# A change to a kernel

A Trainium2 kernel in raw Bass. Each change is traced through the code before it is run; then its result is given, and at the end why.

## The inputs

From the reference program:

~~~python
kernel_name = 'mk_macaron_d4_jaxref_r8_2a4abe'
~~~

The reference program's inputs, by name, type and shape:

~~~text
L0_attn_w: float32 [16, 256, 128]
L0_attn_Wq: float32 [128, 128]
L0_attn_Wk: float32 [128, 128]
L0_attn_Wv: float32 [128, 128]
L0_attn_Wr: float32 [128, 128]
L0_attn_u_bias: float32 [16, 8]
L0_attn_v_bias: float32 [16, 8]
L0_ffn_bn_gamma: float32 [128]
L0_ffn_bn_beta: float32 [128]
L0_ffn_w_q: float32 [2048, 128]
L0_ffn_keys_p: float32 [8, 32, 2, 128]
L0_ffn_down: float32 [8192, 128]
L0_ffn_up: float32 [8192, 128]
L1_attn_W_qkv: float32 [384, 128]
L1_attn_W_o: float32 [128, 128]
L1_ffn_wqkv: float32 [2, 128, 1536]
L1_ffn_q_scale: float32 [2, 64]
L1_ffn_k_scale: float32 [2, 64]
L1_ffn_wo: float32 [2, 512, 128]
L1_ffn_ln_g: float32 [2, 128]
L1_ffn_ln_b: float32 [2, 128]
L1_ffn_w1: float32 [2, 128, 682]
L1_ffn_b1: float32 [2, 682]
L1_ffn_w2: float32 [2, 341, 128]
L1_ffn_b2: float32 [2, 128]
L2_attn_W_q: float32 [128, 128]
L2_attn_W_k: float32 [128, 128]
L2_attn_W_v: float32 [128, 128]
L2_attn_b_q: float32 [128]
L2_attn_b_k: float32 [128]
L2_attn_b_v: float32 [128]
L2_ffn_router_w: float32 [128, 64]
L2_ffn_gate_w: float32 [64, 128, 64]
L2_ffn_up_w: float32 [64, 128, 64]
L2_ffn_down_w: float32 [64, 64, 128]
L2_ffn_shared_gate_w: float32 [128, 64]
L2_ffn_shared_up_w: float32 [128, 64]
L2_ffn_shared_down_w: float32 [64, 128]
L3_attn_latent_queries: float32 [1, 64, 16, 8]
L3_attn_W_k: float32 [128, 128]
L3_attn_W_v: float32 [128, 128]
L3_attn_W_g: float32 [1024, 128]
L3_attn_W_p: float32 [128, 128]
L3_ffn_w_gate: int32 [384, 128]
L3_ffn_w_up: int32 [384, 128]
L3_ffn_w_down: int32 [128, 384]
~~~

## The kernel

This version passes the check below. Parts that the changes do not touch are left out, as marked.

~~~python
from contextlib import ExitStack
import numpy as np
import concourse.bass as bass
from concourse import mybir
F32 = mybir.dt.float32
I32 = mybir.dt.int32
U32 = mybir.dt.uint32
ALU = mybir.AluOpType
ACT = mybir.ActivationFunctionType
AX = mybir.AxisListType.X
ds = bass.ds
P = 128
D = 128
NB = 16
L = 256
# ... lines 16 to 55 left out
    turn = np.zeros((D, 2, L))
# ... lines 57 to 79 left out
    half = np.arange(0, 64, 2, dtype=f)
    inv = (1.0 / 10000.0 ** (half / f(64))).astype(f).astype(np.float64)
    base = ((half + 0.4 * 64) / (1.4 * 64)).astype(np.float64)
# ... lines 83 to 105 left out
    return eng.dma_start(dst, src, allow_slow_non_contiguous=True).then_inc(sem, 16)
# ... lines 107 to 110 left out
        turned = ph.ps("turned", [P, NBLK, BLK])
        loaded = [ph.sem(f"loaded{q}") for q in range(4)]
        turned_up = ph.sem("turned_up")
        rows = x.rearrange("b (u p) c -> p (b u) c", p=P)
# ... lines 115 to 139 left out
        rows = ph.sb("rows", [P, NT, D])
        turned = ph.ps("turned", [P, NBLK, BLK])
# ... lines 142 to 175 left out
        at = [slice(s * BLK, (s + 1) * BLK) for s in range(NBLK)]
# ... lines 177 to 180 left out
        src = hs if learned else X
# ... lines 182 to 242 left out
    scale = D ** -0.5
# ... lines 244 to 247 left out
        S, E = ph.sb("S", [P, 2, L]), ph.sb("E", [P, 2, L])
        ET = ph.sb("ET", [P, 2, 2, P])
        least, total, share = (ph.sb(n, [P, 2]) for n in ("least", "total", "share"))
# ... lines 251 to 254 left out
        SC, TU = ph.ps("SC", [P, 2, 512]), ph.ps("TU", [P, 2, 512])
# ... lines 256 to 258 left out
        sm = {n: ph.sem(n) for n in names}
# ... lines 260 to 320 left out
                    dve.tensor_copy(xs[:, :], XN[:, seq]).then_inc(sm["staged"], 1)
# ... lines 322 to 349 left out
def head_attention(nc, tag, kind, R, XN, A, W, ident):
    nh, width, strip, ostrip, scale = HEADS[kind], WIDTH[kind], STRIP, OUT_STRIP[kind], SCALE[kind]
# ... lines 352 to 356 left out
    keys = (lambda t: L) if kind == "rel" else (lambda t: P * (t + 1))
# ... lines 358 to 361 left out
    with Phase(nc, tag) as ph:
# ... lines 363 to 365 left out
        S, E = ph.sb("S", [P, RS, L]), ph.sb("E", [P, RE, L])
        ET = ph.sb("ET", [P, RT, 2, P])
        least, total, share = (ph.sb(n, [P, 2 * NU]) for n in ("least", "total", "share"))
        oT = ph.sb("oT", [P, GO, L])
        PJ = ph.ps("PJ", [P, 2, 512])
        SC = ph.ps("SC", [P, NSC, 512])
        TU = ph.ps("TU", [P, NTU, 512])
        OT = ph.ps("OT", [P, 2, 512])
        wq, wk, wv = (ph.sb(n, [P, VW]) for n in ("wq", "wk", "wv"))
        wo = ph.sb("wo", [P, GO, D])
# ... lines 376 to 380 left out
            qk, rest1, rest2 = (ph.sb(n, [P, 2, L]) for n in ("qk", "rest1", "rest2"))
            part = ph.sb("part", [P, 3, 2, L], BF)
# ... lines 383 to 385 left out
        if kind == "rel":
            qv = ph.sb("qv", [P, 2, L])
            TP = ph.ps("TP", [P, 512])
            ub, vb = ph.sb("ub", [P, 1]), ph.sb("vb", [P, 1])
            wr = ph.sb("wr", [P, nh, 2, P])
            turn = ph.sb("turn", [P, 2, L])
# ... lines 392 to 409 left out
        sm = {n: ph.sem(n) for n in names}
# ... lines 411 to 429 left out
        with nc.Block() as block:
# ... lines 431 to 490 left out
                def stage(q):
                    if not isinstance(q, int) or q > 0:
                        pool.wait_ge(sm["v_made"], q)
                        pool.sem_inc(sm["passed"], 1)
                    pool.tensor_copy(xs[:, :], XN[:, ds(q * L, L)]).then_inc(sm["staged"], 1)
# ... lines 496 to 501 left out
                def split(q):
                    n = 5 * q
                    pool.wait_ge(sm["qk_ready"], q + 1)
                    if not isinstance(q, int) or q > 0:
                        pool.wait_ge(sm["spread_made"], G * q)
                    pool.sem_inc(sm["passed"], 1)
                    pool.tensor_copy(part[:, 0, :, :], qk[:, :, :]).then_inc(sm["split"], 1)
                    pool.wait_ge(sm["split"], n + 1)
                    pool.tensor_tensor(rest1[:, :, :], qk[:, :, :], part[:, 0, :, :], ALU.subtract).then_inc(sm["split"], 1)
                    pool.wait_ge(sm["split"], n + 2)
                    pool.sem_inc(sm["passed"], 1)
                    pool.tensor_copy(part[:, 1, :, :], rest1[:, :, :]).then_inc(sm["split"], 1)
                    pool.wait_ge(sm["split"], n + 3)
                    pool.tensor_tensor(rest2[:, :, :], rest1[:, :, :], part[:, 1, :, :], ALU.subtract).then_inc(sm["split"], 1)
                    pool.wait_ge(sm["split"], n + 4)
                    pool.sem_inc(sm["passed"], 1)
                    pool.tensor_copy(part[:, 2, :, :], rest2[:, :, :]).then_inc(sm["split"], 1)
# ... lines 519 to 523 left out
                        pool.tensor_tensor(qk[:, :, :], parts[:, 0, :, :], parts[:, 1, :, :], ALU.add).then_inc(sm["qk_ready"], 1)
# ... lines 525 to 547 left out
                def body(g, j):
                    if kind == "rel":
                        rel_step(g, j)
                    prepare(*ahead(g, j))
# ... lines 552 to 698 left out
                def body(g, j):
                    if kind == "rel" and j % 2 == 0:
                        make_a(j // 2 + 1, 2 * nh * g)
                    score(g, j)
                    if j >= turn_lag:
                        turn_up(g, j - turn_lag)
                    if j >= value_lag:
                        value(g, j - value_lag)
                    prepare(*ahead(g, j))
                    if j >= NU:
                        epilogue(*behind(g, j))
# ... lines 710 to 719 left out
            def _(act):
# ... lines 721 to 752 left out
                def raise_up(g, j):
# ... lines 754 to 758 left out
                    act.activation(E[:, j % RE, 0:nk], S[:, j % RS, 0:nk], ACT.Exp, bias=least[:, at:at + 1],
                                   scale=-1.0, accum_out=total[:, at:at + 1]).then_inc(sm["exped"], 1)
                def share_out(g, j):
                    n, nk, at = units(g, j), keys(j % 2), j % (2 * NU)
                    act.wait_ge(sm["summed"], n + 1)
                    act.activation(E[:, j % RE, 0:nk], E[:, j % RE, 0:nk], ACT.Copy,
                                   scale=share[:, at:at + 1]).then_inc(sm["shared"], 1)
# ... lines 766 to 772 left out
                def body(g, j):
                    prepare(*ahead(g, j))
                    if j % NU == NU // 2 + value_lag:
                        copy_output(2 * g + j // NU, 0)
                    if j >= NU and j % NU == value_lag:
                        copy_output(2 * g + j // NU - 1, 1)
                    if j >= exp_lag:
                        raise_up(g, j - exp_lag)
                    if kind == "win":
                        if j >= share_lag:
                            share_out(g, j - share_lag)
                    elif j >= turn_lag:
                        copy_turned(g, j - turn_lag)
                steps(act, prepare, body)
            @block.vector
            def _(dve):
                dve.sem_inc(sm["added"], 1)
# ... lines 790 to 794 left out
                def stage(q):
                    dve.tensor_copy(xs[0:64, :], XN[0:64, ds(q * L, L)])
                    dve.tensor_copy(xs[64:P, 1:L], XN[64:P, ds(q * L, L - 1)]).then_inc(sm["staged"], 1)
                def split(q, n):
                    if n == 0:
                        dve.wait_ge(sm["qk_ready"], q + 1)
                        if not isinstance(q, int) or q > 0:
                            dve.wait_ge(sm["spread_made"], G * q)
                    else:
                        dve.wait_ge(sm["split"], 5 * q + n)
                    whole, rest = (qk, rest1, rest2)[n // 2], (rest1, rest2, None)[n // 2]
                    if n % 2 == 0:
                        dve.tensor_copy(part[:, n // 2, :, :], whole[:, :, :]).then_inc(sm["split"], 1)
                    else:
                        dve.tensor_tensor(rest[:, :, :], whole[:, :, :], part[:, n // 2, :, :], ALU.subtract).then_inc(sm["split"], 1)
                def prepare(q, parity, s):
                    later = not isinstance(q, int) or q > 0
                    if small and s == 14:
                        dve.wait_ge(sm["projected"], q + 1)
                        if kind == "rel":
                            src = PJ[:, 0, :]
                            dve.tensor_scalar(qv[:, parity, :], src[:, 0:L], vb[:, 0:1], None, ALU.add)
                            dve.tensor_scalar(qk[:, 0, :], src[:, 0:L], ub[:, 0:1], None, ALU.add)
                            dve.tensor_copy(qk[:, 1, :], src[:, L:2 * L]).then_inc(sm["qk_ready"], 1)
# ... lines 819 to 851 left out
                        dve.tensor_tensor(R[:, ds(e * L, L)], PJ[:, 0, 0:L], R[:, ds(e * L, L)], ALU.add).then_inc(sm["added"], 1)
# ... lines 853 to 858 left out
                def shift(g, j):
                    n, t = units(g, j), j % 2
                    nk = keys(t)
                    if kind == "rel":
                        dve.wait_ge(sm["bd_ready"], n + 1)
                        add = bd[:, t, :]
                    else:
                        dve.wait_ge(sm["scored"], n + 1)
                        add = mask[:, t, 0:nk]
                    if j >= RS:
                        dve.wait_ge(sm["exped"], n - RS + 1)
                    dve.sem_inc(sm["passed"], 1)
# ... lines 871 to 873 left out
                def copy_turned(g, j):
                    n, nk = units(g, j), keys(j % 2)
                    dve.wait_ge(sm["turned"], n + 1)
                    if j >= RT:
                        dve.wait_ge(sm["valued"], n - RT + 1)
                    dve.tensor_copy(ET[:, j % RT, 0:nk // P, :],
                                    TU[:, j % NTU, 0:nk].rearrange("p (c q) -> p c q", q=P)).then_inc(sm["turned_copied"], 1)
                def share_out(g, j):
                    n, nk, at = units(g, j), keys(j % 2), j % (2 * NU)
                    dve.wait_ge(sm["exped"], n + 1)
                    dve.reciprocal(share[:, at:at + 1], total[:, at:at + 1]).then_inc(sm["summed"], 1)
# ... lines 885 to 887 left out
                    dve.tensor_scalar(E[:, j % RE, 0:nk], E[:, j % RE, 0:nk], share[:, at:at + 1], None,
                                      ALU.mult).then_inc(sm["shared"], 1)
                def mask_products(g, j):
                    n, t = units(g, j), j % 2
                    dve.wait_ge(sm["scored"], n + 1)
# ... lines 893 to 897 left out
                def body(g, j):
                    prepare(*ahead(g, j))
                    if j >= NU:
                        epilogue(*behind(g, j))
                    if j >= shift_lag:
                        shift(g, j - shift_lag)
                    if kind == "rel":
                        mask_products(g, j)
                    if j >= share_lag:
                        share_out(g, j - share_lag)
                    if kind == "win" and j >= turn_lag:
                        copy_turned(g, j - turn_lag)
                    if kind == "rel" and j % 2 == 0:
                        make_parts(j // 2 + 1, 2 * nh * g)
                if kind == "win":
                    dve.wait_ge(sm["cleared"], 1)
                    stage(0)
# ... lines 915 to 918 left out
                for j in range(START):
                    body(0, j)
                with dve.Fori(0, NB // 2) as g:
                    for j in range(START, 2 * NU + START):
                        body(g, j)
def window_attention(nc, tag, R, A, W, ident):
    NH, HD, VW = 8, 64, 512
    BF = mybir.dt.bfloat16
    with Phase(nc, tag) as ph:
        xs = ph.sb("xs", [P, 2, L])
        wq, wk, wv = (ph.sb(n, [P, VW]) for n in ("wq", "wk", "wv"))
        wo = ph.sb("wo", [P, 4, D])
        tab = ph.sb("tab", [P, 2, 2, 2, HD])
        qs = ph.sb("qs", [P, 2, 2, HD])
# ... lines 933 to 936 left out
        sq, m1, m2 = (ph.sb(n, [P, 2, NH, HD]) for n in ("sq", "m1", "m2"))
        ssum, clipped, log, inv, near, fine = (ph.sb(n, [P, 2, 2 * NH]) for n in ("ssum", "clipped", "log", "inv", "near", "fine"))
        qk = ph.sb("qk", [P, 2, 2, NH, HD])
        QKT = ph.sb("QKT", [P, 2, 4, L])
        E0, E1 = ph.sb("E0", [P, NH, P]), ph.sb("E1", [P, NH, L])
        nmax = ph.sb("nmax", [P, 16])
        ETa, ETb = ph.sb("ETa", [P, 4, P]), ph.sb("ETb", [P, 4, P])
        V = ph.sb("V", [P, 2, 2, NH, HD + 1])
        rec = ph.sb("rec", [P, 16])
        O = ph.sb("O", [P, 2, 4, 2, HD])
# ... lines 947 to 962 stand in the diff
                load(sp, wq[:, :], W["q"], sm["loaded"])
                load(sp, wk[:, :], W["k"], sm["loaded"])
                load(sp, wv[:, :], W["v"], sm["loaded"])
                load(sp, wo[:, :, :], W["o"], sm["loaded"])
                load(sp, tab[:, :, :, :, :], A["xpos_rows"], sm["loaded"])
                load(sp, qs[:, :, :, :], W["qk_scale_rows"], sm["loaded"])
                load(sp, band[:, :, :], A["band"], sm["loaded"])
            @block.gpsimd
            def _(pool):
                pool.memset(xs[:, :, :], 0.0).then_inc(sm["cleared"], 1)
                pool.memset(E1[:, :, :], 0.0).then_inc(sm["cleared"], 1)
                pool.memset(V[:, :, :, :, :], 1.0).then_inc(sm["cleared"], 1)
                pool.memset(back[:, :], 10.0 * float(np.log(2.0))).then_inc(sm["back_set"], 1)
                pool.tensor_copy(identb[:, :], ident[:, :]).then_inc(sm["tables"], 1)
                pool.wait_ge(sm["loaded"], loads)
                pool.wait_ge(sm["cleared"], 3)
                for g in range(4):
                    pool.tensor_copy(mask0[:, g, :], band[:, 0, 0:P]).then_inc(sm["tables"], 1)
                for g in range(2):
                    pool.tensor_copy(mask1[:, g, :], band[:, 1, 64:L]).then_inc(sm["tables"], 1)
# ... lines 983 to 1161 stand in the diff
                    act.wait_ge(sm["maxed"], 3 * n + u + 1)
                    heads, w = (4, P) if u == 0 else (2, 192)
                    at = (0, 8, 12)[u]
                    for b in range(2):
                        for g in range(heads):
                            hh = b * heads + g
# ... lines 1168 to 1218 stand in the diff
                        return tab[:, t, d, :, lo:hi].rearrange("p w (o c) -> p w o c", o=1).broadcast_to([P, 2, NH, hi - lo])
                    dve.tensor_tensor(m1[:, :, :, :], src, table(0, 0, HD), ALU.mult)
# ... lines 1221 to 1230 stand in the diff
                    dve.wait_ge(sm["inverted"], 2 * n + t + 1)
                    dve.tensor_tensor(near[:, t, :], inv[:, t, :], inv[:, t, :], ALU.mult).then_inc(sm["doubled"], 1)
# ... lines 1233 to 1239 stand in the diff
                    dve.wait_ge(sm["scored"], 3 * n + u + 1)
                    heads, w = (4, P) if u == 0 else (2, 192)
                    at = (0, 8, 12)[u]
                    src = S[:, :, 0:heads * w].rearrange("p b (g k) -> p b g k", g=heads)
                    dst = nmax[:, at:at + 2 * heads].rearrange("p (b g) -> p b g", b=2)
                    dve.tensor_reduce(dst, src, AX, ALU.max, negate=True).then_inc(sm["maxed"], 1)
# ... lines 1246 to 1301 stand in the diff
    NC = 3
    width = [min(P, HID - c * P) for c in range(NC)]
    U = 2
    with Phase(nc, tag) as ph:
        wg, wu = ph.sb("wg", [P, HID]), ph.sb("wu", [P, HID])
        wd = ph.sb("wd", [P, NC, D])
        gate_on, hid = ph.sb("gate_on", [P, 2, BLK]), ph.sb("hid", [P, U, NC, BLK])
        G, UP = ph.ps("G", [P, 2, BLK]), ph.ps("UP", [P, 2, BLK])
        OUT = ph.ps("OUT", [P, U, BLK])
        names = "loaded weights_ready gate_made up_made gated hidden out_made trip_done".split()
        sm = {n: ph.sem(n) for n in names}
# ... lines 1313 to 1318 left out
        with nc.Block() as block:
            @block.sync
            def _(sp):
                if gelu:
# ... lines 1323 to 1326 left out
                    for dst, o in ((ba, 0), (bg, HID)):
                        load(sp, dst[:, 0:2], W["b1"][o:o + 2 * P].rearrange("(c p) -> p c", p=P), sm["loaded"])
                        load(sp, dst[0:width[2], 2:3], W["b1"][o + 2 * P:o + HID].rearrange("(p c) -> p c", c=1), sm["loaded"])
# ... lines 1330 to 1335 left out
            def _(pe):
# ... lines 1337 to 1339 left out
                with pe.Fori(0, NBLK // U) as g:
                    pe.wait_ge(sm["trip_done"], g + 1)
                    def down(s):
                        pe.wait_ge(sm["hidden"], NC * (U * g + s) + NC)
                        for c in range(NC):
                            last = pe.matmul(OUT[:, s, :], wd[0:width[c], c, :], hid[0:width[c], s, c, :],
                                             start=c == 0, stop=c == NC - 1)
                        last.then_inc(sm["out_made"], 1)
                    for k in range(U * NC):
                        s, c = k // NC, k % NC
                        x = XN[:, ds((U * g + s) * BLK, BLK)]
# ... lines 1351 to 1375 left out
            def _(dve):
                dve.sem_inc(sm["trip_done"], 1)
                dve.wait_ge(sm["loaded"], loads)
                if not gelu:
                    for dst, src in ((wg, ig), (wu, iu)):
                        dve.tensor_scalar(dst[:, :], src[:, :], 1.0 / 127.0, None, ALU.mult).then_inc(sm["weights_ready"], 1)
                    dve.tensor_scalar(wd[:, :, :], idn[:, :, :], 1.0 / 127.0, None, ALU.mult).then_inc(sm["weights_ready"], 1)
                with dve.Fori(0, NBLK // U) as g:
                    def residual(s):
                        dve.wait_ge(sm["out_made"], U * g + s + 1)
                        at = ds((U * g + s) * BLK, BLK)
                        if gelu:
                            o = dve.scalar_tensor_tensor(R[:, at], OUT[:, s, :], b2[:, 0:1], R[:, at], ALU.add, ALU.add)
                        else:
                            o = dve.scalar_tensor_tensor(R[:, at], OUT[:, s, :], 0.5, R[:, at], ALU.mult, ALU.add)
                        if s == U - 1:
                            o.then_inc(sm["trip_done"], 1)
# ... lines 1393 to 1411 left out
def latent_attention(nc, tag, X, XN, A, W, ident):
    scale = 8 ** -0.5
    NP_ = 8
    with Phase(nc, tag) as ph:
# ... lines 1416 to 1431 left out
        PJ, PV = ph.ps("PJ", [P, 512]), ph.ps("PV", [P, 512])
        SC, GA, TR = ph.ps("SC", [P, 2, 512]), ph.ps("GA", [P, 2, 512]), ph.ps("TR", [P, 2, 512])
# ... lines 1434 to 1436 left out
        sm = {n: ph.sem(n) for n in names}
# ... lines 1438 to 1441 left out
        with nc.Block() as block:
# ... lines 1443 to 1527 left out
            def _(act):
                def copy_values(n):
                    act.wait_ge(sm["v_made"], n + 1)
                    act.activation(V[:, :], PV[:, 0:P], ACT.Copy).then_inc(sm["v_copied"], 1)
# ... lines 1532 to 1534 left out
                def exponentials(n):
                    act.wait_ge(sm["s2_made"], n + 1)
                    act.activation(pr[:, :, :], s2[:, :, :], ACT.Exp).then_inc(sm["s_exped"], 1)
                    act.wait_ge(sm["g1_made"], 4 * n + 4)
                    act.activation(g2[:, 1, :, :], g1[:, 1, :, :], ACT.Exp, scale=scale).then_inc(sm["g_exped"], 1)
# ... lines 1540 to 1559 left out
                dve.sem_inc(sm["added"], 1)
                dve.wait_ge(sm["loaded"], loads)
                def stage(q):
                    if not isinstance(q, int):
                        dve.wait_ge(sm["g_made"], 4 * q)
                    dve.tensor_copy(xs[:, :], XN[:, ds(q * L, L)]).then_inc(sm["staged"], 1)
                    for n in range(2):
                        o = dve.tensor_copy(xopen[:, n, :], XN[:, ds(q * L + n * P, 64)])
                    o.then_inc(sm["staged"], 1)
# ... lines 1569 to 1615 left out
                    dve.tensor_tensor(X[:, at], PJ[:, 0:L], X[:, at], ALU.add).then_inc(sm["added"], 1)
def product_key_experts(nc, tag, X, XN, A, W, ident, eps):
    NH, NK, E = 8, 32, 1024
    U = 2
    NU = U * NH
    RING, W_RING = 8, 4
    with Phase(nc, tag) as ph:
        wq = ph.sb("wq", [P, 16, P])
        keys = ph.sb("keys", [P, 2, NH, NK])
# ... lines 1625 to 1635 left out
        S, sg, w = ph.sb("S", [P, RING, E]), ph.sb("sg", [P, RING, E]), ph.sb("w", [P, W_RING, E])
# ... lines 1637 to 1641 left out
        OUT = ph.ps("OUT", [P, 512])
        names = ("loaded stats moments sds invs scales negs affine fused_made fused_ready normed sim_made sim_copied "
                 "tops cands bests summed sigm weighed w_turned h_made h_on mixed out_made added passed").split()
        sm = {n: ph.sem(n) for n in names}
# ... lines 1646 to 1675 left out
                    pe.wait_ge(sm["normed"], tile + 1)
# ... lines 1677 to 1742 left out
                dve.sem_inc(sm["added"], 1)
# ... lines 1744 to 1793 left out
                    dve.scalar_tensor_tensor(X[:, at], OUT[:, 0:U * P], 0.5, X[:, at], ALU.mult, ALU.add).then_inc(sm["added"], 1)
NE, CAP = 64, 64
NPAIRS = NE // 2
def routed_experts(nc, tag, X, XN, A, W, ident, rows_dram):
    NPAIR = NE // 2
    with ExitStack() as keep:
        place = keep.enter_context(nc.sbuf_tensor(f"{tag}_place", [P, NT, NE], F32))
        vals = keep.enter_context(nc.sbuf_tensor(f"{tag}_vals", [P, NT, NPAIR, 3], F32))
# ... lines 1802 to 1813 left out
        rows = ph.sb("rows", [P, U, P])
# ... lines 1815 to 1818 left out
        before = ph.sb("before", [P, 2, NE])
# ... lines 1820 to 1822 left out
        sm = {n: ph.sem(n) for n in names}
# ... lines 1824 to 1932 left out
        R = 6
        hot = ph.sb("hot", [P, R, GE * CAP], BF)
        part = ph.sb("part", [P, NT, NPAIRS, 9], BF)
# ... lines 1936 to 1940 left out
        sm = {n: ph.sem(n) for n in names}
# ... lines 1942 to 1953 left out
                dve.tensor_copy(p9[:, :, 0:3], v3).then_inc(sm["split"], 1)
                dve.wait_ge(sm["split"], 1)
                dve.tensor_tensor(r1, v3, p9[:, :, 0:3], ALU.subtract).then_inc(sm["split"], 1)
                dve.wait_ge(sm["split"], 2)
                dve.tensor_copy(p9[:, :, 3:6], r1).then_inc(sm["split"], 1)
                dve.wait_ge(sm["split"], 3)
                dve.tensor_tensor(r2, r1, p9[:, :, 3:6], ALU.subtract).then_inc(sm["split"], 1)
                dve.wait_ge(sm["split"], 4)
                dve.tensor_copy(p9[:, :, 6:9], r2).then_inc(sm["split"], 1)
# ... lines 1963 to 2010 left out
        sm = {n: ph.sem(n) for n in names}
# ... lines 2012 to 2093 left out
        R = 4
        hot = ph.sb("hot", [P, R, BLK], BF)
        part = ph.sb("part", [P, 3, NPAIR, P], BF)
# ... lines 2097 to 2102 left out
        sm = {n: ph.sem(n) for n in names}
# ... lines 2104 to 2293 left out
~~~

## The check

Each version is built for the chip and then run in the instruction-level simulator with its race detector on. The run must end, and the outputs must be finite and agree with the reference within bounds. A version can fail by a data race, a semaphore race, a deadlock, NaN or inf, wrong values, a read of memory that it has not written, or a refusal by the build. The simulator fills memory that was never written with NaN and refuses most reads of bytes that still belong to an earlier tile.

## Change 1, to the kernel above

~~~diff
--- before.py
+++ after.py
@@ -947,16 +947,28 @@
         oT = ph.sb("oT", [P, 4, L])
         PJ, S, TU, OV = (ph.ps(n, [P, 2, 512]) for n in ("PJ", "S", "TU", "OV"))
         names = ("loaded cleared tables back_set staged qk_made v_made squared m_made ssummed clipped logged inverted "
-                 "doubled halved refined rotated qk_ready turned_qk v_copied scored maxed exped turned0 turned1 copied0 copied1 valued "
-                 "recips normed final added").split()
+                 "doubled halved refined rotated qk_ready turned_qk v_copied scored maxed exped turned0 turned1 copied0 "
+                 "copied1 valued recips normed final added").split()
         sm = {n: ph.sem(n) for n in names}
         loads = 16 * 7
+        LAST = NB - 1
         flat = (lambda ap: ap.rearrange("p w (h c) -> p w h c", c=HD))
-        def later(n):
-            return not isinstance(n, int) or n > 0
-        FIRST, USES = 2, 6
+        def first(n):
+            return isinstance(n, int) and n == 0
+        def last_one(n):
+            return isinstance(n, int) and n == LAST
         def use(n, k):
-            return FIRST + USES * n + k
+            if first(n) and k == 0:
+                return 2
+            if last_one(n) and k > 3:
+                k -= 1
+            return 1 + 6 * n + k
+        def sequences(engine, body):
+            body(0, 0)
+            with engine.Fori(0, (NB - 2) // 2) as i:
+                for odd in range(2):
+                    body(2 * i + 1 + odd, 1 - odd)
+            body(LAST, LAST % 2)
         with nc.Block() as block:
             @block.sync
             def _(sp):
@@ -983,179 +995,177 @@
                 for t in range(2):
                     pool.tensor_tensor(tab[:, t, :, :, :], tab[:, t, :, :, :], qs[:, :, :, :], ALU.mult).then_inc(sm["tables"], 1)
                 def stage(n, par):
-                    if isinstance(n, int):
-                        pool.wait_ge(sm["tables"], 9)
-                    else:
-                        pool.wait_ge(sm["v_made"], n - 1)
-                        pool.wait_ge(sm["qk_ready"], 2 * n - 1)
                     pool.tensor_copy(xs[0:64, par, :], R[0:64, ds(n * L, L)]).then_inc(sm["staged"], 1)
                     pool.tensor_copy(xs[64:P, par, 1:L], R[64:P, ds(n * L, L - 1)]).then_inc(sm["staged"], 1)
                 def rotate(n, t):
-                    pool.wait_ge(sm["staged"], 4 if isinstance(n, int) else 2 * n + 2 + 2 * t)
                     pool.wait_ge(sm["m_made"], 2 * n + t + 1)
-                    if not isinstance(n, int) or (n > 0):
+                    if not first(n):
                         pool.wait_ge(sm["turned_qk"], 2 * n + t - 1)
                     pool.tensor_tensor(qk[:, t, :, :, :], m1[:, :, :, :], m2[:, :, :, :], ALU.add).then_inc(sm["rotated"], 1)
+                def scale(n, t):
                     pool.wait_ge(sm["rotated"], 2 * n + t + 1)
                     pool.wait_ge(sm["refined"], 2 * n + t + 1)
                     one = qk[:, t, :, :, :].rearrange("p w h c -> p (w h) c")
-                    scale = fine[:, t, :].rearrange("p (h o) -> p h o", o=1).broadcast_to([P, 2 * NH, HD])
-                    pool.tensor_tensor(one, one, scale, ALU.mult).then_inc(sm["qk_ready"], 1)
+                    share = fine[:, t, :].rearrange("p (h o) -> p h o", o=1).broadcast_to([P, 2 * NH, HD])
+                    pool.tensor_tensor(one, one, share, ALU.mult).then_inc(sm["qk_ready"], 1)
+                pool.wait_ge(sm["tables"], 9)
                 stage(0, 0)
                 stage(1, 1)
+                pool.wait_ge(sm["staged"], 4)
                 rotate(0, 0)
+                scale(0, 0)
                 rotate(0, 1)
+                scale(0, 1)
                 rotate(1, 0)
-                with pool.Fori(0, NB // 2) as i:
-                    for par in range(2):
-                        n = 2 * i + par
-                        stage(n + 2, par)
-                        rotate(n + 1, 1)
-                        rotate(n + 2, 0)
+                def sequence(n, par):
+                    if last_one(n):
+                        return
+                    pool.wait_ge(sm["v_made"], n + 1)
+                    pool.wait_ge(sm["rotated"], 2 * n + 3)
+                    stage(n + 2, par)
+                    pool.wait_ge(sm["staged"], 2 * n + 6)
+                    scale(n + 1, 0)
+                    rotate(n + 1, 1)
+                    scale(n + 1, 1)
+                    rotate(n + 2, 0)
+                sequences(pool, sequence)
             @block.tensor
             def _(pe):
                 pe.wait_ge(sm["loaded"], loads)
                 pe.wait_ge(sm["tables"], 9)
                 pe.wait_ge(sm["cleared"], 3)
                 def project(n, par, t):
-                    if t == 0:
-                        pe.wait_ge(sm["staged"], 2 * n + 2)
-                        if later(n):
-                            pe.wait_ge(sm["v_copied"], n)
-                    else:
-                        pe.wait_ge(sm["m_made"], 2 * n + 1)
                     x = xs[:, par, t * P:(t + 1) * P]
+                    pe.wait_ge(sm["staged"], 2 * n + 2)
                     pe.matmul(PJ[:, 0, :], x, wq[:, :], start=True, stop=True)
                     pe.matmul(PJ[:, 1, :], x, wk[:, :], start=True, stop=True).then_inc(sm["qk_made"], 1)
                 def values(n, par):
-                    pe.wait_ge(sm["m_made"], 2 * n + 2)
+                    pe.wait_ge(sm["squared"], 2 * n + 3)
                     for t in range(2):
                         last = pe.matmul(PJ[:, t, :], xs[:, par, t * P:(t + 1) * P], wv[:, :], start=True, stop=True)
                     last.then_inc(sm["v_made"], 1)
                 def score(n, u):
-                    if later(n):
+                    if not (first(n) and u == 0):
                         pe.wait_ge(sm["exped"], 3 * n + u)
-                    elif u > 0:
-                        pe.wait_ge(sm["exped"], u)
                     t, heads, w = (0, 4, P) if u == 0 else (1, 2, 192)
-                    first = 0 if u < 2 else 2
+                    base = 0 if u < 2 else 2
                     for b in range(2):
                         m = mask0[:, :, :] if u == 0 else mask1[:, :, :]
                         pe.matmul(S[:, b, 0:heads * w], identb[:, :], m, start=True, stop=False, skip_group_check=True)
                     for g in range(heads):
                         for b in range(2):
                             rows = slice(64 * b, 64 * b + 64)
-                            last = pe.matmul(S[:, b, g * w:(g + 1) * w], QKT[rows, 0, first + g, t * P:(t + 1) * P],
-                                             QKT[rows, 1, first + g, t * 64:t * 64 + w], start=False, stop=True,
+                            last = pe.matmul(S[:, b, g * w:(g + 1) * w], QKT[rows, 0, base + g, t * P:(t + 1) * P],
+                                             QKT[rows, 1, base + g, t * 64:t * 64 + w], start=False, stop=True,
                                              skip_group_check=True)
                     last.then_inc(sm["scored"], 1)
-                def source(u, k):
-                    if u == 0:
-                        return [E0[:, 4 * k + i, :] for i in range(4)]
-                    return [E1[:, 4 * (u - 1) + 2 * k + i // 2, i % 2 * P:(i % 2 + 1) * P] for i in range(4)]
                 def turn(bank, at, blocks):
                     if not (isinstance(at, int) and at == 0):
                         pe.wait_ge(sm[f"copied{bank}"], at)
                     for i, block_ in enumerate(blocks):
                         last = pe.transpose(TU[:, bank, i * P:(i + 1) * P], block_, ident[:, :])
                     last.then_inc(sm[f"turned{bank}"], 1)
-                    return last
                 def turn_unit(n, u):
                     pe.wait_ge(sm["exped"], 3 * n + u + 1)
-                    if u < 2:
-                        turn(0, use(n, u), source(u, 0))
-                        turn(1, use(n, u), source(u, 1))
-                    else:
-                        turn(1, use(n, 3), source(u, 0))
-                        turn(0, use(n, 4), source(u, 1))
-                def turn_qk(n, t, at1, at0):
+                    for k in range(2):
+                        if u == 0:
+                            blocks = [E0[:, 4 * k + i, :] for i in range(4)]
+                        else:
+                            blocks = [E1[:, 4 * (u - 1) + 2 * k + i // 2, i % 2 * P:(i % 2 + 1) * P] for i in range(4)]
+                        turn(k, use(n, 2 * u), blocks)
+                def turn_qk(n, t, at):
                     pe.wait_ge(sm["qk_ready"], 2 * n + t + 1)
-                    turn(1, at1, [qk[:, t, 0, 2 * g:2 * g + 2, :] for g in range(4)])
-                    turn(0, at0, [qk[:, t, 1, 2 * g:2 * g + 2, :] for g in range(4)])
+                    turn(1, at, [qk[:, t, 0, 2 * g:2 * g + 2, :] for g in range(4)])
+                    turn(0, at, [qk[:, t, 1, 2 * g:2 * g + 2, :] for g in range(4)])
                     pe.sem_inc(sm["turned_qk"], 1)
+                def turn_out(n, at):
+                    pe.wait_ge(sm["normed"], 3 * n + 3)
+                    for t in range(2):
+                        turn(t, at, [O[:, t, g, :, :] for g in range(4)])
+                def output(n, at):
+                    for k in range(2):
+                        pe.wait_ge(sm[f"copied{k}"], at + 1)
+                    for t in range(2):
+                        for g in range(4):
+                            last = pe.matmul(OV[:, 1, t * P:(t + 1) * P], wo[:, g, :], oT[:, g, t * P:(t + 1) * P],
+                                             start=g == 0, stop=g == 3)
+                    last.then_inc(sm["final"], 1)
                 def attend(n, par, u):
                     pe.wait_ge(sm["v_copied"], n + 1)
-                    if u == 0:
-                        pe.wait_ge(sm["added"], n + 1)
                     for k in range(2):
-                        if u < 2:
-                            pe.wait_ge(sm[f"copied{k}"], use(n, u) + 1)
-                        else:
-                            pe.wait_ge(sm[f"copied{1 - k}"], use(n, 3 + k) + 1)
+                        pe.wait_ge(sm[f"copied{k}"], use(n, 2 * u) + 1)
                         ET = (ETa, ETb)[k]
                         if u == 0:
-                            pe.wait_ge(sm["normed"], 4 * n + k + 1)
                             for i in range(4):
                                 last = pe.matmul(OV[:, k, i * 65:(i + 1) * 65], ET[:, i, :], V[:, par, 0, 2 * i + k, :],
                                                  start=True, stop=True)
-                            last.then_inc(sm["valued"], 1)
                         else:
-                            if k == 0:
-                                pe.wait_ge(sm["normed"], 4 * n + u + 2)
                             for g in range(2):
                                 h = 2 * g + k
                                 for c in range(2):
                                     last = pe.matmul(OV[:, u - 1, h * 65:(h + 1) * 65], ET[:, 2 * g + c, :],
                                                      V[:, par, c, 4 * (u - 1) + h, :], start=c == 0, stop=c == 1)
-                            if k == 1:
-                                last.then_inc(sm["valued"], 1)
-                def turn_out(n, t, bank, at):
-                    pe.wait_ge(sm["normed"], 4 * n + 2 * t + 4)
-                    turn(bank, at, [O[:, t, g, :, :] for g in range(4)])
-                def output(n):
-                    pe.wait_ge(sm["copied0"], use(n, 2) + 1)
-                    pe.wait_ge(sm["copied1"], use(n, 5) + 1)
-                    pe.wait_ge(sm["added"], n + 1)
-                    for t in range(2):
-                        for g in range(4):
-                            last = pe.matmul(OV[:, t, 260:388], wo[:, g, :], oT[:, g, t * P:(t + 1) * P], start=g == 0, stop=g == 3)
-                    last.then_inc(sm["final"], 1)
+                    last.then_inc(sm["valued"], 1)
                 project(0, 0, 0)
+                pe.wait_ge(sm["squared"], 1)
                 project(0, 0, 1)
-                values(0, 0)
-                turn_qk(0, 0, 0, 0)
+                pe.wait_ge(sm["squared"], 2)
+                project(1, 1, 0)
+                turn_qk(0, 0, 0)
                 pe.wait_ge(sm["copied0"], 1)
                 pe.wait_ge(sm["copied1"], 1)
                 score(0, 0)
-                project(1, 1, 0)
-                turn_qk(0, 1, 1, 1)
-                with pe.Fori(0, NB // 2) as i:
-                    for par in range(2):
-                        n = 2 * i + par
-                        pe.wait_ge(sm["copied0"], use(n, 0))
-                        pe.wait_ge(sm["copied1"], use(n, 0))
-                        score(n, 1)
+                values(0, 0)
+                turn_qk(0, 1, 1)
+                def sequence(n, par):
+                    pe.wait_ge(sm["copied0"], use(n, 0))
+                    pe.wait_ge(sm["copied1"], use(n, 0))
+                    score(n, 1)
+                    turn_unit(n, 0)
+                    if not last_one(n):
+                        pe.wait_ge(sm["v_copied"], n + 1)
                         project(n + 1, 1 - par, 1)
-                        turn_unit(n, 0)
-                        attend(n, par, 0)
-                        score(n, 2)
+                    if not first(n):
+                        turn_out(n - 1, use(n, 1))
+                    attend(n, par, 0)
+                    score(n, 2)
+                    turn_unit(n, 1)
+                    pe.wait_ge(sm["normed"], 3 * n + 1)
+                    if not first(n):
+                        output(n - 1, use(n, 1))
+                    if not last_one(n):
+                        turn_qk(n + 1, 0, use(n, 3))
+                        pe.wait_ge(sm["squared"], 2 * n + 4)
+                        project(n + 2, par, 0)
+                    attend(n, par, 1)
+                    if not last_one(n):
+                        pe.wait_ge(sm["copied0"], use(n, 3) + 1)
+                        pe.wait_ge(sm["copied1"], use(n, 3) + 1)
+                        score(n + 1, 0)
+                    turn_unit(n, 2)
+                    if not last_one(n):
                         values(n + 1, 1 - par)
-                        turn_unit(n, 1)
-                        attend(n, par, 1)
-                        turn_out(n, 0, 0, use(n, 2))
-                        turn_qk(n + 1, 0, use(n, 2), use(n, 3))
-                        pe.wait_ge(sm["copied1"], use(n, 2) + 1)
-                        pe.wait_ge(sm["copied0"], use(n, 3) + 1)
-                        score(n + 1, 0)
-                        project(n + 2, par, 0)
-                        turn_unit(n, 2)
-                        attend(n, par, 2)
-                        turn_qk(n + 1, 1, use(n, 4), use(n, 5))
-                        turn_out(n, 1, 1, use(n, 5))
-                        output(n)
+                        turn_qk(n + 1, 1, use(n, 5))
+                    if not first(n):
+                        pe.wait_ge(sm["added"], n)
+                    attend(n, par, 2)
+                sequences(pe, sequence)
+                turn_out(LAST, use(LAST, 5))
+                output(LAST, use(LAST, 5))
             @block.scalar
             def _(act):
+                act.preload_act_table_set("natural_log_exp_and_others")
                 act.wait_ge(sm["back_set"], 1)
                 def square(n, t):
-                    act.wait_ge(sm["qk_made"], 2 * n + t + 1)
-                    if later(n) or t > 0:
+                    act.wait_ge(sm["m_made"], 2 * n + t + 1)
+                    if not (first(n) and t == 0):
                         act.wait_ge(sm["ssummed"], 2 * n + t)
                     act.activation(sq[:, :, :, :], flat(PJ[:, :, :]), ACT.Square).then_inc(sm["squared"], 1)
                 def invert(n, t):
                     act.wait_ge(sm["clipped"], 2 * n + t + 1)
                     act.activation(log[:, t, :], clipped[:, t, :], ACT.Ln, scale=2.0 ** 20).then_inc(sm["logged"], 1)
                     act.wait_ge(sm["logged"], 2 * n + t + 1)
-                    if later(n):
+                    if not first(n):
                         act.wait_ge(sm["refined"], 2 * n + t - 1)
                     act.activation(inv[:, t, :], log[:, t, :], ACT.Exp, scale=-0.5, bias=back[:, 0:1]).then_inc(sm["inverted"], 1)
                 def exponentials(n, u):
@@ -1168,51 +1178,53 @@
                             out = E0[:, hh, :] if u == 0 else E1[:, 4 * (u - 1) + hh, 64:L]
                             last = act.activation(out, S[:, b, g * w:(g + 1) * w], ACT.Exp, bias=nmax[:, at + hh:at + hh + 1])
                     last.then_inc(sm["exped"], 1)
-                def copy(at, dst):
-                    act.wait_ge(sm["turned0"], at + 1)
-                    act.activation(dst, TU[:, 0, :].rearrange("p (i c) -> p i c", i=4), ACT.Copy).then_inc(sm["copied0"], 1)
+                def copy(bank, at, dst):
+                    act.wait_ge(sm[f"turned{bank}"], at + 1)
+                    act.activation(dst, TU[:, bank, :].rearrange("p (i c) -> p i c", i=4), ACT.Copy).then_inc(sm[f"copied{bank}"], 1)
                 def copy_values(n, par):
                     act.wait_ge(sm["v_made"], n + 1)
                     act.activation(V[:, par, :, :, 0:HD], flat(PJ[:, :, :]), ACT.Copy).then_inc(sm["v_copied"], 1)
-                def keys(t):
-                    return QKT[:, 1, :, t * P:(t + 1) * P]
-                act.preload_act_table_set("natural_log_exp_and_others")
+                def half(w, t):
+                    return QKT[:, w, :, t * P:(t + 1) * P]
                 act.wait_ge(sm["cleared"], 3)
                 square(0, 0)
                 invert(0, 0)
                 square(0, 1)
-                copy_values(0, 0)
                 invert(0, 1)
-                copy(0, keys(0))
+                copy(0, 0, half(1, 0))
                 exponentials(0, 0)
                 square(1, 0)
-                copy(1, keys(1))
+                copy_values(0, 0)
+                copy(0, 1, half(1, 1))
                 invert(1, 0)
-                with act.Fori(0, NB // 2) as i:
-                    for par in range(2):
-                        n = 2 * i + par
-                        copy(use(n, 0), ETa[:, :, :])
-                        exponentials(n, 1)
+                def sequence(n, par):
+                    copy(0, use(n, 0), ETa[:, :, :])
+                    exponentials(n, 1)
+                    if not first(n):
+                        copy(0, use(n, 1), oT[:, :, 0:P])
+                    if not last_one(n):
                         square(n + 1, 1)
-                        copy(use(n, 1), ETa[:, :, :])
-                        exponentials(n, 2)
+                    copy(0, use(n, 2), ETa[:, :, :])
+                    exponentials(n, 2)
+                    if not last_one(n):
                         invert(n + 1, 1)
+                        copy(1, use(n, 3), half(0, 0))
+                        copy(0, use(n, 3), half(1, 0))
+                        square(n + 2, 0)
+                    copy(0, use(n, 4), ETa[:, :, :])
+                    if not last_one(n):
+                        exponentials(n + 1, 0)
+                        copy(0, use(n, 5), half(1, 1))
                         copy_values(n + 1, 1 - par)
-                        copy(use(n, 2), oT[:, :, 0:P])
-                        copy(use(n, 3), keys(0))
-                        copy(use(n, 4), ETb[:, :, :])
-                        exponentials(n + 1, 0)
-                        square(n + 2, 0)
-                        copy(use(n, 5), keys(1))
                         invert(n + 2, 0)
+                sequences(act, sequence)
+                copy(0, use(LAST, 5), oT[:, :, 0:P])
             @block.vector
             def _(dve):
-                dve.sem_inc(sm["normed"], 2)
-                dve.sem_inc(sm["added"], 1)
                 dve.wait_ge(sm["tables"], 9)
                 def multiply(n, t):
-                    dve.wait_ge(sm["squared"], 2 * n + t + 1)
-                    if later(n) or t > 0:
+                    dve.wait_ge(sm["qk_made"], 2 * n + t + 1)
+                    if not (first(n) and t == 0):
                         dve.wait_ge(sm["rotated"], 2 * n + t)
                     src = flat(PJ[:, :, :])
                     def table(d, lo, hi):
@@ -1221,10 +1233,10 @@
                     dve.tensor_tensor(m2[:, :, :, 0:32], src[:, :, :, 32:HD], table(1, 0, 32), ALU.mult)
                     dve.tensor_tensor(m2[:, :, :, 32:HD], src[:, :, :, 0:32], table(1, 32, HD), ALU.mult).then_inc(sm["m_made"], 1)
                 def sum_squares(n, t):
+                    dve.wait_ge(sm["squared"], 2 * n + t + 1)
                     dve.tensor_reduce(ssum[:, t, :], sq[:, :, :, :].rearrange("p w h c -> p (w h) c"), AX, ALU.add).then_inc(sm["ssummed"], 1)
                     dve.wait_ge(sm["ssummed"], 2 * n + t + 1)
-                    if later(n):
-                        dve.wait_ge(sm["logged"], 2 * n + t - 1)
+                    if not first(n):
                         dve.wait_ge(sm["refined"], 2 * n + t - 1)
                     dve.tensor_scalar(clipped[:, t, :], ssum[:, t, :], 1e-24, None, ALU.max).then_inc(sm["clipped"], 1)
                 def refine(n, t):
@@ -1233,7 +1245,7 @@
                     dve.wait_ge(sm["doubled"], 2 * n + t + 1)
                     dve.scalar_tensor_tensor(near[:, t, :], near[:, t, :], -0.5, clipped[:, t, :], ALU.mult, ALU.mult).then_inc(sm["halved"], 1)
                     dve.wait_ge(sm["halved"], 2 * n + t + 1)
-                    if later(n):
+                    if not first(n):
                         dve.wait_ge(sm["qk_ready"], 2 * n + t - 1)
                     dve.scalar_tensor_tensor(fine[:, t, :], near[:, t, :], 1.5, inv[:, t, :], ALU.add, ALU.mult).then_inc(sm["refined"], 1)
                 def largest(n, u):
@@ -1246,56 +1258,70 @@
                 def copy(at, dst):
                     dve.wait_ge(sm["turned1"], at + 1)
                     dve.tensor_copy(dst, TU[:, 1, :].rearrange("p (i c) -> p i c", i=4)).then_inc(sm["copied1"], 1)
-                def normalize(n, k):
-                    bank = (0, 1, 0, 1)[k]
-                    dst = O[:, 0, :, k, :] if k < 2 else O[:, 1, 2 * (k - 2):2 * (k - 1), :, :].rearrange("p g b c -> p (g b) c")
-                    src = OV[:, bank, 0:260].rearrange("p (h c) -> p h c", c=65)
-                    dve.wait_ge(sm["valued"], 4 * n + k + 1)
-                    dve.reciprocal(rec[:, 4 * k:4 * k + 4], src[:, :, 64]).then_inc(sm["recips"], 1)
-                    dve.wait_ge(sm["recips"], 4 * n + k + 1)
-                    share = rec[:, 4 * k:4 * k + 4].rearrange("p (h o) -> p h o", o=1).broadcast_to([P, 4, HD])
-                    dve.tensor_tensor(dst, src[:, :, 0:HD], share, ALU.mult).then_inc(sm["normed"], 1)
+                def normalize(n, u):
+                    dve.wait_ge(sm["valued"], 3 * n + u + 1)
+                    if u == 0:
+                        src = OV[:, :, 0:260].rearrange("p k (h c) -> p k h c", c=65)
+                        part = rec[:, 0:8].rearrange("p (k h) -> p k h", k=2)
+                        dst = O[:, 0, :, :, :].rearrange("p g k c -> p k g c")
+                        dve.reciprocal(part, src[:, :, :, 64]).then_inc(sm["recips"], 1)
+                        dve.wait_ge(sm["recips"], 3 * n + 1)
+                        share = rec[:, 0:8].rearrange("p (k h o) -> p k h o", k=2, o=1).broadcast_to([P, 2, 4, HD])
+                        dve.tensor_tensor(dst, src[:, :, :, 0:HD], share, ALU.mult).then_inc(sm["normed"], 1)
+                    else:
+                        src = OV[:, u - 1, 0:260].rearrange("p (h c) -> p h c", c=65)
+                        part = rec[:, 4 + 4 * u:8 + 4 * u]
+                        dst = O[:, 1, 2 * (u - 1):2 * u, :, :].rearrange("p g b c -> p (g b) c")
+                        dve.reciprocal(part, src[:, :, 64]).then_inc(sm["recips"], 1)
+                        dve.wait_ge(sm["recips"], 3 * n + u + 1)
+                        share = part.rearrange("p (h o) -> p h o", o=1).broadcast_to([P, 4, HD])
+                        dve.tensor_tensor(dst, src[:, :, 0:HD], share, ALU.mult).then_inc(sm["normed"], 1)
                 def residual(n):
                     dve.wait_ge(sm["final"], n + 1)
-                    at = R[:, ds(n * L, L)].rearrange("p (t c) -> p t c", t=2)
-                    dve.tensor_tensor(at, OV[:, :, 260:388], at, ALU.add).then_inc(sm["added"], 1)
+                    at = R[:, ds(n * L, L)]
+                    dve.tensor_tensor(at, OV[:, 1, 0:L], at, ALU.add).then_inc(sm["added"], 1)
                 def queries(t):
                     return QKT[:, 0, :, t * P:(t + 1) * P]
                 multiply(0, 0)
                 sum_squares(0, 0)
+                refine(0, 0)
                 multiply(0, 1)
-                refine(0, 0)
                 sum_squares(0, 1)
                 refine(0, 1)
                 copy(0, queries(0))
+                multiply(1, 0)
                 largest(0, 0)
-                multiply(1, 0)
+                sum_squares(1, 0)
                 copy(1, queries(1))
-                sum_squares(1, 0)
-                refine(1, 0)
-                with dve.Fori(0, NB // 2) as i:
-                    for par in range(2):
-                        n = 2 * i + par
-                        largest(n, 1)
-                        copy(use(n, 0), ETb[:, :, :])
+                def sequence(n, par):
+                    largest(n, 1)
+                    copy(use(n, 0), ETb[:, :, :])
+                    if not last_one(n):
+                        refine(n + 1, 0)
                         multiply(n + 1, 1)
-                        normalize(n, 0)
-                        normalize(n, 1)
+                    if not first(n):
+                        copy(use(n, 1), oT[:, :, P:L])
+                    normalize(n, 0)
+                    largest(n, 2)
+                    copy(use(n, 2), ETb[:, :, :])
+                    if not last_one(n):
                         sum_squares(n + 1, 1)
-                        largest(n, 2)
-                        copy(use(n, 1), ETb[:, :, :])
-                        normalize(n, 2)
-                        copy(use(n, 2), queries(0))
+                    if not first(n):
+                        residual(n - 1)
+                    if not last_one(n):
                         refine(n + 1, 1)
+                        multiply(n + 2, 0)
+                    normalize(n, 1)
+                    if not last_one(n):
                         largest(n + 1, 0)
-                        copy(use(n, 3), ETa[:, :, :])
-                        multiply(n + 2, 0)
-                        normalize(n, 3)
-                        copy(use(n, 4), queries(1))
+                    copy(use(n, 4), ETb[:, :, :])
+                    if not last_one(n):
                         sum_squares(n + 2, 0)
-                        copy(use(n, 5), oT[:, :, P:L])
-                        residual(n)
-                        refine(n + 2, 0)
+                        copy(use(n, 5), queries(1))
+                    normalize(n, 2)
+                sequences(dve, sequence)
+                copy(use(LAST, 5), oT[:, :, P:L])
+                residual(LAST)
 def gated_ffn(nc, tag, kind, R, XN, W):
     gelu = kind == "gelu"
     HID = 341 if gelu else 384
~~~

### Trace

1. The diff in order.
 - Names and `use`: `LAST = 15`; `use` numbers the TU turns; `sequences` peels n=0 and n=15.
 - Pool: `stage` (xs, staged), `rotate`/`scale` split (qk, rotated, qk_ready), waits moved.
 - PE: `project`, `values` (PJ), `score` (S), turns (TU), `turn_out`/`output` delayed by one sequence (O, oT, OV bank 1), `attend` (OV, valued three per sequence).
 - ACT: `square` now follows m_made; `copy` takes a bank; one bank-1 copy fills queries(0).
 - DVE: `multiply` first, `normalize` in three parts, `residual` from `OV[:, 1, 0:L]`; the initial increments of normed and added are gone.

2. Turn numbers. Do PE, ACT and DVE agree? The prologue makes turns 0 and 1 in each bank. For n=0: unit 0 is 2, unit 1 is 3, qk(1,0) is 4, unit 2 is 5, qk(1,1) is 6. For n=1: 7, out(0)=8, 9, 10, 11, 12. For n=14, k=5 is 90. For n=15: 91, 92, 93, then k=4 gives 94 and k=5 gives 95. There is no gap. `copied` must reach 96 for the last output, and both engines make that last copy.

3. copied1 now has two producers, DVE and ACT (`copy(1, use(n, 3), half(0, 0))`). Can a wait be met by the wrong one? ACT waits turned1 >= use(n,3)+1. PE made that turn only after copied1 >= use(n,3), so DVE's earlier copy is complete. DVE's copy of use(n,4) likewise follows a PE wait that includes ACT's increment. The increments form a chain.

4. PJ. Does ACT collide with DVE in its banks? `multiply` waits qk_made; `square` waits m_made; PE rewrites after squared. In seq n: v_copied >= n+1 precedes project(n+1,1), squared >= 2n+4 precedes project(n+2,0), and squared >= 2n+5 precedes values(n+1). square(n+2,0) brings exactly 2n+5. The prologue uses 1, 2, 3. No two engines share a bank.

5. OV. attend(n,0) writes both banks, after turn_out(n-1) waited normed >= 3n. output(n-1) writes bank 1 after normed >= 3n+1, when normalize(n,0) has read it. attend(n,1) writes bank 0 while residual reads bank 1. attend(n,2) writes bank 1 after added >= n; residual(n-1) brings added to n now that the initial increment is gone. For n=0 no residual is pending, and normed >= 1 covers it. After n=15, normed >= 48 precedes the last output. Each accumulation group finishes before the next `start`, so clearing the bits of the bank harms none.

6. S, E and QKT. score(n+1,0) waits exped >= 3n+3 and copied >= use(n,3)+1. Keys and queries t=0 are overwritten only after turned of use(n,3), issued after score(n,2). score(n+1,1) waits use(n+1,0)=use(n,5)+1: 7 for n=0, 91 for n=14. The TensorE page of the Trainium skill states that matmuls complete in program order, so a later turn's increment covers earlier reads of QKT, ETa, ETb, E0, E1, V and oT.

7. SBUF chains. `sum_squares` lost its logged wait: may clipped be overwritten while Ln reads it? refined >= 2n+t-1 needs inverted, which follows logged, so the read is over. fine waits qk_ready, inv waits refined, sq waits ssummed, m1/m2 wait rotated. xs: stage(n+2) waits v_made >= n+1, after every project(n). O: normalize(n,0) waits valued 3n+1, after turn_out(n-1).

8. qk against its transposes. `rotate` waits turned_qk, raised by `pe.sem_inc`, which stands alone. The PSUM page of the Trainium skill warns that a trailing sequencer increment is no completion signal. Does another wait cover it? rotate(n+2,0) waits m_made, hence qk_made of project(n+2,0), issued after turn_qk(n+1,0): covered. rotate(n+1,1) is covered by project(n+1,1). In the prologue project(1,1,0) now precedes turn_qk(0,0). There multiply(1,0) follows DVE `copy(0, queries(0))`, which waits turned1, so the bank-1 reads are covered. The four bank-0 reads of `qk[:, 0, 1]` have only the bare increment ahead of rotate(1,0). In time, the DVE copy and four-instruction multiply lie between. How the detector treats a bare `sem_inc` is not printed; this stays as a risk.

9. Deadlock, middle trip n=7. DVE: largest(7,1), copy 43, refine(8,0), multiply(8,1) needing qk_made 18 from PE before attend. Copy 44 needs turn_out(6), normed 21. residual(6) needs output(6), which needs normed 22 from normalize(7,0), already issued. multiply(9,0) needs project(9,0) behind turn_qk(8,0): qk_ready 17 from scale(8,0), refined 17 done. It also needs rotated 18, which needs m_made 18, done. largest(8,0) needs ACT's use-3 copies after invert(8,1), fed by sum_squares(8,1). sum_squares(9,0) needs square(9,0), before exponentials(8,0) on ACT. attend(7,2) needs added 7, done. Nothing circles.

10. Prologue and end. values(0) needs squared 3; ACT reaches square(1,0) after exponentials(0,0), whose largest(0,0) follows multiply(1,0) and score(0,0), and score precedes values on PE. Trip n=14 stages, projects and squares sequence 16: staged 34, qk_made 33, squared 33, all met. Its R read at 16*L is below the old read at 17*L. rotate(16,0) needs turned_qk 31, given by turn_qk(15,0). n=15 skips all look-ahead on each engine.

11. Shapes. `normalize` u=0: src, dst and share are all [P,2,4,64]; O is indexed g,k and permuted to k,g, matching head 2i+k. One PSUM tensor input, DVE is legal. `recips` orders each reciprocal before its use. output's 256 columns fit bank 1; ACT and DVE oT halves match bank t.

12. Weighing: counts, banks and order close everywhere. The riskiest access is rotate(1,0) overwriting qk behind bare `pe.sem_inc(sm["turned_qk"], 1)`. The line meant to close it is `pool.wait_ge(sm["turned_qk"], 2 * n + t - 1)`; if the detector refuses that, a data race comes first. The forecast is a pass, with that reservation.

Verdict before the run: it passes the check (chance of passing: 66 in 100).

### Result

The version failed with a data race.

~~~text
RaceCondition: Single-core race (core 0)
WRITE(l1a_att0_qk) without proper synchronization with prior op READ(l1a_att0_qk) which is PE instruction #10725, but this WRITE is only synchronized with PE instructions through #10724.
Prior Instruction I-6867 :  PE Matmult out=[dt.float32@l1a_att0_TU_set:[[1024, 128], [1, 128]]] in=[dt.float32@ident_set:[[128, 128], [1, 128]], dt.float32@l1a_att0_qk_set+512:[[2048, 128], [1, 128]]] start_tensor_calc=True stop_tensor_calc=True is_transpose=True tile_size=(128, 128) tile_position=(0, 0) 
Current Instruction I-6723 :  PL TensorTensor wait:S[l1a_att0_turned_qk]>=1 out=[dt.float32@l1a_att0_qk_set:[[2048, 128], [1, 1024]]] in=[dt.float32@l1a_att0_m1_set:[[1024, 128], [1, 1024]], dt.float32@l1a_att0_m2_set:[[1024, 128], [1, 1024]]] op=AluOpType.add  update:S[l1a_att0_rotated]++1
~~~

## Trying a fix

Step 8 found it. The pool write waiting turned_qk>=1 is rotate(1,0); PE matmult #10725 reads qk+512, that is qk[:, 0, 1], the first bank-0 transpose. Synchronization through #10724 is the last bank-1 transpose, reached through turned1. A completion wait on turned0 must cover bank 0.

~~~diff
--- before.py
+++ after.py
@@ -1017,4 +1017,5 @@
                 rotate(0, 1)
                 scale(0, 1)
+                pool.wait_ge(sm["turned0"], 1)
                 rotate(1, 0)
                 def sequence(n, par):
~~~

turned0 reaches 1 on completion of the last bank-0 transpose of turn_qk(0,0), so all eight reads precede rotate(1,0). That turn needs qk_ready 1, staged 4 and squared 2, none behind the new wait, so no cycle arises. Only PE raises turned0, in order, so later increments are safe. Later rotations follow a projection issued after their transposes. The remaining risk is a second fault deeper in the loop or its peeled ends that the early race hid. Chance of passing: 85 in 100.

The patched version passed the check.

The run confirms that a `turned0` wait before `rotate(1, 0)` removes the race and that the check finds no second fault behind it; the patched version was not run on a chip. The patch cures the fault and adds no order beyond what the `turned_qk` wait meant, so it gives up no part of the change. The later rotations still get their order from the next projection, since the bare `pe.sem_inc` remains; they need no mending.

## Why change 1 failed

The deciding rule, from the PSUM page of the Trainium skill and borne out by the runs, is that a sequencer-only increment waits for dispatch, not completion. Before the change, `project(1, 1, 0)` followed `turn_qk(0, 0, 0, 0)`, so the `qk_made` wait behind `m_made` covered both banks.

On a chip the ordering is missing too, but a DVE copy and the three `tensor_tensor` instructions of `multiply(1, 0)` lie between. Whether wrong data would appear was not tested.

The trace in hindsight. Step 8 reached the exact access: "The four bank-0 reads of `qk[:, 0, 1]` have only the bare increment ahead of rotate(1,0)." It then set this beside elapsed time ("In time, the DVE copy and four-instruction multiply lie between") and left the detector's treatment open. The count in that sentence is also wrong: `multiply` has three instructions, one into `m1` and two into `m2`. Step 12 turned that into a pass.

The assumption was that a bare increment might count as order, or that a long gap might. The check fails a version by a data race, which needs no wrong value and is not excused by a long gap, and the skill warning cited in the same step says that such an increment is no completion signal. Step 12's "counts, banks and order close everywhere" is therefore false, and contradicts step 8.

The other uses in step 8 stand on recount, and the patched version passed with them unchanged: `rotate(n+2, 0)` is covered by `project(n + 2, par, 0)` and `rotate(n+1, 1)` by `project(n + 1, 1 - par, 1)`, each issued after the transposes in question.

To carry over. When matmuls are reordered around a bare `pe.sem_inc`, find for each guarded read a completion increment that the writer waits for, directly or through other engines, attached to that matmul, to a later one or to a drain after it; if only the bare increment is left, with no drain of PE and no wait by PE for that matmul's completion between the matmul and it, count the pair as unordered, however long the gap.
